# A change to a kernel

A Trainium2 kernel in raw Bass. Each change is traced through the code before it is run; then its result is given, and at the end why.

## The inputs

The reference program's inputs, by name, type and shape:

~~~text
x: float32 [6250, 256]
src: int32 [100000]
dst: int32 [100000]
edge_attr_3: float32 [100000, 3]
L0_gnn_W: float32 [256, 256]
L0_gnn_a_src: float32 [8, 32]
L0_gnn_a_dst: float32 [8, 32]
L0_gnn_edge_W: float32 [256, 3]
L0_gnn_edge_b: float32 [256]
L0_gnn_bias: float32 [256]
L0_mix_w_norm1: float32 [256]
L0_mix_w_qkv: float32 [256, 768]
L0_mix_w_out: float32 [256, 256]
L0_mix_b_out: float32 [256]
L0_mix_w_norm2: float32 [256]
L0_ffn_Wg: float32 [8, 256]
L0_ffn_bg: float32 [8]
L0_ffn_W1: float32 [8, 1024, 256]
L0_ffn_b1: float32 [8, 1024]
L0_ffn_W2: float32 [8, 256, 1024]
L0_ffn_b2: float32 [8, 256]
~~~

## The kernel

This version passes the check below. Parts that the changes do not touch are left out, as marked.

~~~python
from contextlib import ExitStack
import numpy as np
import concourse.bass as bass
from concourse import mybir
ALU = mybir.AluOpType
ACT = mybir.ActivationFunctionType
AX = mybir.AxisListType
F32 = mybir.dt.float32
BF16 = mybir.dt.bfloat16
I32 = mybir.dt.int32
P = 128
D = 256
KC = D // P
HEADS = 8
HD = D // HEADS
N = 6250
NT = 50
# ... lines 18 to 29 left out
SG = 4
# ... lines 31 to 34 left out
ATT_EPS = 1e-6
class Steps:
    def __init__(self, base=0):
        self.base, self.n = base, 0
# ... lines 39 to 57 stand in the diff
        block = ctx.enter_context(nc.Block())
        @block.gpsimd
        def _(pool):
            step = Steps()
            nc.gpsimd.memset(c.ident[:], 0.0).then_inc(pool_step, 1)
            pool.wait_ge(pool_step, step.last())
            nc.gpsimd.affine_select(out=c.ident[:], in_=c.ident[:], compare_op=ALU.not_equal, fill=1.0,
                                    base=0, pattern=[[-1, P]], channel_multiplier=1).then_inc(pool_step, 1)
            pool.wait_ge(pool_step, step.last())
            nc.gpsimd.tensor_copy(c.ident16[:], c.ident[:])
            nc.gpsimd.memset(c.ones[:], 1.0)
            nc.gpsimd.memset(c.minus_half[:], -0.5)
            nc.gpsimd.iota(c.lane16[:], [[1, P]], base=0, channel_multiplier=0,
                           allow_small_or_imprecise_dtypes=True)
def fold_weights(nc, c, W, WT, a_src, a_dst, w_norm1, w_qkv, wall):
    with ExitStack() as ctx:
        sb = lambda name, shape, dt=F32: ctx.enter_context(nc.sbuf_tensor(name, shape, dt))
        sem = semaphores(nc, ctx)
# ... lines 76 to 80 left out
        block = ctx.enter_context(nc.Block())
        @block.sync
        def _(sp):
            sp.dma_start(w_rows[:], W.rearrange("(c p) k -> p c k", p=P)).then_inc(weights_in, 16)
            sp.dma_start(wall[:, :, 0:D], WT.rearrange("(c p) n -> p c n", p=P)).then_inc(weights_in, 16)
            qkv = w_qkv.rearrange("(c p) n -> p c n", p=P)
            sp.dma_start(wall[:, :, COL_QK:COL_QK + 2 * D], qkv[:, :, 0:2 * D]).then_inc(weights_in, 16)
            sp.dma_start(wall[:, :, COL_V:COL_V + D], qkv[:, :, 2 * D:3 * D]).then_inc(weights_in, 16)
            sp.dma_start(norm1[:], w_norm1.rearrange("(c p) -> p c", p=P),
                         allow_slow_non_contiguous=True).then_inc(weights_in, 16)
            sp.wait_ge(att_zero, 1)
            for h in range(HEADS):
                rows = slice(HD * h % P, HD * h % P + HD)
                for j, a in enumerate((a_dst, a_src)):
                    sp.dma_start(att[rows, HD * h // P, j * HEADS + h:j * HEADS + h + 1],
                                 a[h, :].rearrange("(d o) -> d o", o=1),
                                 allow_slow_non_contiguous=True).then_inc(att_in, 16)
        @block.vector
        def _(dve):
            nc.vector.memset(att[:], 0.0).then_inc(att_zero, 1)
            dve.wait_ge(weights_in, 5 * 16)
            for k in range(KC):
                nc.vector.tensor_scalar(wall[:, k, COL_V:COL_S], wall[:, k, COL_V:COL_S], norm1[:, k:k + 1], None,
                                        ALU.mult).then_inc(scaled, 1)
            dve.wait_ge(folded, 1)
            nc.vector.tensor_copy(wall[:, :, COL_S:WALL], c.ps[0][:, 0:KC * 2 * HEADS].rearrange("p (k n) -> p k n", k=KC))
        @block.tensor
        def _(pe):
            pe.wait_ge(weights_in, 5 * 16)
            pe.wait_ge(att_in, 16 * 2 * HEADS)
            for k in range(KC):
                for m in range(KC):
                    last = nc.tensor.matmul(c.ps[0][:, k * 2 * HEADS:(k + 1) * 2 * HEADS],
                                            w_rows[:, m, k * P:(k + 1) * P], att[:, m, :],
                                            start=(m == 0), stop=(m == KC - 1))
            last.then_inc(folded, 1)
def wait_apart(eng, sem, value, passed):
    eng.wait_ge(sem, value)
    if not isinstance(value, int):
        eng.sem_inc(passed, 1)
def again(t, k):
    return not isinstance(t, int) or t >= k
def pipeline(eng, n, stages, unroll=2):
    far = max(lag for lag, _ in stages)
    def turn(T, r, j):
# ... lines 126 to 138 left out
def row_norms(nc, c, x, x_all, mean, rstd, r1):
    with ExitStack() as ctx:
        sb = lambda name, shape, dt=F32: ctx.enter_context(nc.sbuf_tensor(name, shape, dt))
        sem = semaphores(nc, ctx)
        CH = 5
# ... lines 144 to 146 left out
        x_in = [sem(f"x_in{n}") for n in range(CH)]
        step_sem, var_ready, rstd_ready, ms_ready = sem("norm_step"), sem("var_ready"), sem("rstd_ready"), sem("ms_ready")
        block = ctx.enter_context(nc.Block())
        @block.sync
        def _(sp):
            for n in range(CH):
                sp.dma_start(x_all[:, n * CT:(n + 1) * CT, :],
                             x[n * CT * P:(n + 1) * CT * P, :].rearrange("(t p) d -> p t d", p=P)).then_inc(x_in[n], 16)
        @block.vector
        def _(dve):
# ... lines 157 to 160 left out
            for n in range(CH):
                dve.wait_ge(x_in[n], 16)
# ... lines 163 to 181 left out
        def _(pool):
            power = c.minus_half[:].broadcast_to([P, NT])
            pool.wait_ge(var_ready, 2)
            nc.gpsimd.tensor_tensor(rstd[:], half[:], power, ALU.pow).then_inc(rstd_ready, 1)
            pool.wait_ge(ms_ready, 1)
            nc.gpsimd.tensor_tensor(r1[:], ms[:], power, ALU.pow)
def project_nodes(nc, c, x_all, mean, rstd, r1, wall, hparts, htab, stab, qtab, xntab):
    with ExitStack() as ctx:
        sb = lambda name, shape, dt=F32: ctx.enter_context(nc.sbuf_tensor(name, shape, dt))
        sem = semaphores(nc, ctx)
        R = 4
        xn, xT = sb("xn", [P, R, D]), sb("xT", [P, R, D])
# ... lines 194 to 198 left out
        xT_made, xT_ready, proj_made = sem("xT_made"), sem("xT_ready"), sem("proj_made")
# ... lines 200 to 206 left out
        block = ctx.enter_context(nc.Block())
        xT_ps = [c.ps[b][:, 0:D] for b in (0, 1)]
# ... lines 209 to 213 left out
        at = lambda buf, t: buf[:, bass.ds(t, 1)]
        @block.sync
        def _(sp):
            def store_xn(t, s, i):
                sp.wait_ge(xn_ready, t + 1)
                sp.dma_start(xntab[bass.ds(t * P, P), :], xn[:, s, :]).then_inc(xn_out[s], 16)
            def store(t, s, i):
# ... lines 221 to 233 left out
        def _(dve):
            def normalise(t, s, i):
                if again(t, R):
                    dve.wait_ge(xT_made, t - R + 1)
                    dve.wait_ge(xn_out[s], 16 * i)
                nc.vector.tensor_scalar(xn[:, s, :], at(x_all, t).rearrange("p o n -> p (o n)"),
                                        at(mean, t), at(rstd, t), ALU.subtract, ALU.mult).then_inc(xn_ready, 1)
# ... lines 241 to 285 left out
        def _(act):
            def copy_xT(t, s, i):
# ... lines 288 to 328 left out
def mix_nodes(nc, c, x, bias, w_out, b_out, w_norm2, qtab, xntab, ytab):
    with ExitStack() as ctx:
        sb = lambda name, shape, dt=F32: ctx.enter_context(nc.sbuf_tensor(name, shape, dt))
        sem = semaphores(nc, ctx)
        wo = sb("wo", [P, KC, D])
        rows_in = sb("rows_in", [P, 3, D])
        kv, mix, ksum = sb("kv", [P, KC, P]), sb("mix", [P, KC, D]), sb("ksum", [P, D])
        q, xn, xt = sb("q2", [P, 2, D]), sb("xn2", [P, 2, D]), sb("xt2", [P, 2, D])
        prod, qz = sb("prod", [P, 2, D]), sb("qz", [P, 2, D])
# ... lines 338 to 345 left out
        y_out = [sem(f"y_out{s}") for s in range(2)]
        prod_ready, dve_step = sem("prod_ready"), sem("dve_step3")
# ... lines 348 to 350 left out
        hb_ready, y_ready = sem("hb_ready"), sem("y_ready")
        block = ctx.enter_context(nc.Block())
# ... lines 353 to 359 left out
        def _(sp):
# ... lines 361 to 364 left out
            def load(t, s, i):
# ... lines 366 to 368 left out
                for buf, table in ((q, qtab), (xn, xntab), (xt, x)):
                    sp.dma_start(buf[:, s, :], table[bass.ds(t * P, P), :]).then_inc(tile_in[s], 16)
            def store(t, s, i):
                sp.wait_ge(y_ready, t + 1)
                sp.dma_start(ytab[bass.ds(t * P, P), :], y[:, s, :]).then_inc(y_out[s], 16)
            pipeline(sp, NT, [(0, load), (3, store)])
            for s in range(2):
                sp.wait_ge(y_out[s], 16 * (NT // 2))
        @block.gpsimd
        def _(pool):
            pool.wait_ge(setup_in, 4 * 16)
            pool.wait_ge(mix_ready, 1)
            def sums(t, s, i):
# ... lines 382 to 384 left out
                nc.gpsimd.tensor_tensor(prod[:, s, :], q[:, s, :], ksum[:], ALU.mult).then_inc(prod_ready, 1)
                nc.gpsimd.tensor_tensor(xn[:, s, :], xn[:, s, :], rows_in[:, 1, :], ALU.add)
                nc.gpsimd.tensor_tensor(xt[:, s, :], xt[:, s, :], rows_in[:, 0, :], ALU.add).then_inc(biased, 1)
            def norm(t, s, i):
                pool.wait_ge(h_ready, t + 1)
                if again(t, 2):
                    pool.wait_ge(y_ready, t - 1)
                    pool.wait_ge(y_out[s], 16 * i)
# ... lines 393 to 402 left out
        def _(dve):
# ... lines 404 to 412 left out
            def weigh(t, s, i):
                dve.wait_ge(prod_ready, t + 1)
                nc.vector.tensor_reduce(den[:, s, :], heads(prod[:, s, :]), AX.X, ALU.add).then_inc(dve_step, 1)
# ... lines 416 to 422 left out
                nc.vector.tensor_tensor(heads(qz[:, s, :]), heads(q[:, s, :]),
                                        z[:, s, :].unsqueeze(2).broadcast_to([P, HEADS, HD]),
                                        ALU.mult).then_inc(qz_ready, 1)
            def add_residual(t, s, i):
                dve.wait_ge(att_made, t + 1)
                if again(t, 2):
                    dve.wait_ge(y_ready, t - 1)
# ... lines 430 to 432 left out
            def finish(t, s, i):
# ... lines 434 to 438 left out
                nc.vector.tensor_tensor(y[:, s, :], y[:, s, :], h[:, s, :], ALU.add).then_inc(y_ready, 1)
# ... lines 440 to 466 left out
        def _(act):
            def copy_qT(t, s, i):
                act.wait_ge(qT_made, t + 1)
                if again(t, 2):
                    act.wait_ge(att_made, t - 1)
                nc.scalar.copy(qT[:, s, :], qT_ps[s]).then_inc(qT_ready, 1)
            def squares(t, s, i):
                act.wait_ge(h_ready, t + 1)
                if again(t, 2):
                    act.wait_ge(r2_ready, t - 1)
                nc.scalar.activation(junk[:, s, :], h[:, s, :], ACT.Square,
                                     accum_out=ss[:, s:s + 1]).then_inc(ss_ready, 1)
            pipeline(act, NT, [(0, copy_qT), (1, squares)])
def plan_steps(nc, c, dst_t, src_t, attr_t, edge_w, wparts, dl, src, keys, blocks, block_row,
               attr_parts):
    with ExitStack() as ctx:
        sb = lambda name, shape, dt=F32: ctx.enter_context(nc.sbuf_tensor(name, shape, dt))
        sem = semaphores(nc, ctx)
# ... lines 485 to 488 left out
        count = sb("count", [P, NT])
# ... lines 490 to 499 left out
        block_i, tiles_i = sb("block_i", [P, SG], I32), sb("tiles_i", [P, SG, 2], I32)
        first_node = sb("first_node", [P, SG])
        dst_i, src_i = sb("dst_i", [P, 2 * SG, P], I32), sb("src_i", [P, 2 * SG, P], I32)
        dst_f, src_f = sb("dst_f", [P, 2 * SG, P]), sb("src_f", [P, 2 * SG, P])
        own = sb("own", [P, 2 * SG, P])
        attr = sb("attr", [P, 2 * SG, 4 * P])
        rest = sb("attr_rest", [P, 4 * P])
        split = sb("split", [P, SG, 3, 4, 2 * P], BF16)
# ... lines 508 to 515 stand in the diff
        @block.sync
        def _(sp):
            sp.dma_start(all_i[:], dst_t.rearrange("(p r) e -> p (r e)", p=COUNT_P)).then_inc(loaded, 16)
            sp.dma_start(ew[:], edge_w).then_inc(loaded, 16)
# ... lines 520 to 524 left out
            sp.wait_ge(blocks_ready, 1)
# ... lines 526 to 528 left out
            sp.dma_start(block_row[:], blocks).then_inc(stored, 16)
            for g in range(SG):
                sp.wait_ge(split_ready, g + 1)
# ... lines 532 to 537 left out
        def _(pool):
            nc.gpsimd.iota(pid[:], [[P, SG]], base=0, channel_multiplier=1,
                           allow_small_or_imprecise_dtypes=True).then_inc(iota_ready, 1)
            pool.wait_ge(tiles_ready, 1)
            for g in range(SG):
                for e in range(2):
                    at = bass.IndirectOffsetOnAxis(ap=tiles_i[:, g, e:e + 1], axis=0)
                    j = 2 * g + e
                    nc.gpsimd.indirect_dma_start(dst_i[:, j, :], None, dst_t, at).then_inc(tables_in, 16)
                    nc.gpsimd.indirect_dma_start(src_i[:, j, :], None, src_t, at).then_inc(tables_in, 16)
                    nc.gpsimd.indirect_dma_start(attr[:, j, :], None, attr_t, at).then_inc(attr_in, 16)
        @block.vector
        def _(dve):
# ... lines 551 to 592 left out
            dve.wait_ge(iota_ready, 1)
# ... lines 594 to 607 left out
            V.tensor_copy(block_i[:], block_f[:]).then_inc(blocks_ready, 1)
            done(V.tensor_copy(tiles_i[:, :, 0], tile_f[:]))
            done(V.tensor_scalar(tile_f[:], tile_f[:], 1.0, None, ALU.add))
            V.tensor_copy(tiles_i[:, :, 1], tile_f[:]).then_inc(tiles_ready, 1)
            done(V.tensor_scalar(first_node[:], block_f[:], float(P), None, ALU.mult))
            dve.wait_ge(tables_in, 4 * SG * 16)
            done(V.tensor_copy(dst_f[:], dst_i[:]))
            V.tensor_copy(src_f[:], src_i[:]).then_inc(fields_ready, 1)
            for g in range(SG):
# ... lines 617 to 622 left out
                V.scalar_tensor_tensor(out=own_g, in0=dst_g, scalar=first_node[:, g:g + 1], in1=own_g,
                                       op0=ALU.add, op1=ALU.mult).then_inc(fields_ready, 1)
# ... lines 625 to 631 left out
            dve.wait_ge(attr_in, 2 * SG * 16)
            for g in range(SG):
# ... lines 634 to 642 left out
                dve.sem_inc(split_ready, 1)
        @block.tensor
        def _(pe):
            pe.wait_ge(counted, NT)
            nc.tensor.matmul(c.ps[0][:, 0:NT], c.ones[0:COUNT_P, :], part[:], start=True, stop=True
                             ).then_inc(summed, 1)
            pe.wait_ge(fields_ready, 1 + SG)
            for g in range(SG):
                if g >= 2:
                    pe.wait_ge(taken, g - 1)
                for j, field in enumerate((dst_f, src_f, own)):
                    for e in range(2):
                        last = nc.tensor.transpose(c.ps[1 + 3 * (g % 2) + j][:, e * P:(e + 1) * P],
                                                   field[:, 2 * g + e, :], c.ident[:])
                last.then_inc(turned, 1)
QUAD = 4
# ... lines 659 to 678 stand in the diff
            sem("enc_made"), sem("enc_ready"), sem("hdst_made"), sem("eprod_ready"))
        red_ready, sum_step, alpha_ready = sem("red_ready"), sem("sum_step"), sem("alpha_ready")
        block = ctx.enter_context(nc.Block())
        turn_ps = [c.ps[b][:, :].bitcast(BF16).rearrange("p (k e) -> p k e", k=TILES) for b in (0, 1)]
        enc_ps, hdst_ps = [c.ps[2], c.ps[3]], [c.ps[4], c.ps[5]]
        sdst_ps = [c.ps[b][:, 0:TILES * HEADS] for b in (6, 7)]
        @block.sync
        def _(sp):
            def load(q, s, i):
                if again(q, 2):
                    sp.wait_ge(enc_made, QUAD * (q - 1))
                for j in range(3):
                    sp.dma_start(att[12 * j:12 * j + 12, s, :],
                                 attr_parts[:, bass.ds(q * QUAD, QUAD), :].rearrange("c p e -> c (p e)")
                                 ).then_inc(att_in[s], 16)
            pipeline(sp, NQ, [(0, load)])
# ... lines 695 to 703 stand in the diff
                for k in range(TILES):
# ... lines 705 to 711 stand in the diff
                pe.wait_ge(onehot_ready, q + 1)
                if again(q, 2):
                    pe.wait_ge(onehotT_ready, q - 1)
                for k in range(TILES):
# ... lines 716 to 722 stand in the diff
                    pe.wait_ge(alpha_ready, q - 1)
                for k in range(QUAD):
                    u, b = q * QUAD + k, k % 2
                    if again(u, 2):
                        pe.wait_ge(enc_ready, u - 1)
# ... lines 728 to 732 left out
                    if again(u, 2):
                        pe.wait_ge(prod_ready, u - 1)
                    rows = lambda j, lo, hi: hparts[:, bass.ds(blk[k], 1), j, lo:hi].rearrange("p o n -> p (o n)")
                    for e in range(2):
                        t = 2 * k + e
                        for j in range(3):
                            nc.tensor.matmul(hdst_ps[b][:, e * D:(e + 1) * D], onehotT[:, s, t, :], rows(j, 0, D),
                                             start=(j == 0), stop=(j == 2))
                        for j in range(3):
# ... lines 742 to 748 stand in the diff
                act.wait_ge(turned, q + 1)
                if again(q, 2):
                    act.wait_ge(hdst_made, QUAD * (q - 1))
                nc.scalar.copy(onehotT[:, s, :, :], turn_ps[s]).then_inc(onehotT_ready, 1)
            def relu(q, s, i):
                for k in range(QUAD):
                    u, b = q * QUAD + k, k % 2
                    act.wait_ge(enc_made, u + 1)
# ... lines 757 to 763 stand in the diff
            def onehots(q, s, i):
                if again(q, 2):
# ... lines 766 to 797 stand in the diff
FAR = 1e30
assert RC * RANGES == 2 * NS
def softmax_numerators(nc, c, keys, alpha, a, key, cross):
    with ExitStack() as ctx:
        sb = lambda name, shape, dt=F32: ctx.enter_context(nc.sbuf_tensor(name, shape, dt))
        sem = semaphores(nc, ctx)
# ... lines 804 to 813 left out
        block = ctx.enter_context(nc.Block())
# ... lines 815 to 873 left out
        def _(dve):
# ... lines 875 to 923 left out
            V.tensor_tensor(a, a, top[:], ALU.mult).then_inc(exp_ready, 1)
def sum_messages(nc, c, htab, dl, src, block_row, alpha, acc):
    with ExitStack() as ctx:
        sb = lambda name, shape, dt=F32: ctx.enter_context(nc.sbuf_tensor(name, shape, dt))
# ... lines 928 to 934 stand in the diff
        block = ctx.enter_context(nc.Block())
        SB = 4
        sum_ps = [c.ps[b][:, 0:HX] for b in range(SB)]
        @block.gpsimd
        def _(pool):
            def gather(q, s, i):
                if again(q, 2):
                    pool.wait_ge(rows_in[s], 16 * TILES * i)
                    pool.wait_ge(sums_made, QUAD * (q - 1))
                nc.gpsimd.tensor_copy(stage[:, s, :], src[:, bass.ds(q * QUAD, QUAD), :].rearrange(
                    "p n e -> p (n e)")).then_inc(staged, 1)
                wait_apart(pool, staged, q + 1, c.passed)
                for k in range(TILES):
                    nc.gpsimd.indirect_dma_start(
                        msg[:, s, k, :], None, htab,
                        bass.IndirectOffsetOnAxis(ap=stage[:, s, k:k + 1], axis=0)).then_inc(rows_in[s], 16)
            pipeline(pool, NQ, [(0, gather)])
        @block.vector
        def _(dve):
            V = nc.vector
            V.memset(acc, 0.0).then_inc(acc_ready, 1)
            def weigh(q, s, i):
                if again(q, 2):
                    dve.wait_ge(sums_made, QUAD * (q - 1))
                for k in range(TILES):
                    last = V.tensor_scalar(
                        onehot[:, s, k, :], c.lane16[:],
                        dl[:, bass.ds(q * QUAD + k // 2, 1), k % 2:k % 2 + 1].rearrange("p a b -> p (a b)"),
                        None, ALU.is_equal)
                last.then_inc(onehot_ready, 1)
                dve.wait_ge(rows_in[s], 16 * TILES * (i + 1))
                for k in range(QUAD):
                    m = msg[:, s, 2 * k:2 * k + 2, :].rearrange("p e (h d) -> p (e h) d", h=HEADS)
                    w = alpha[:, bass.ds((q * QUAD + k) * 2 * HEADS, 2 * HEADS)]
# ... lines 969 to 975 stand in the diff
                    dve.wait_ge(sums_made, u + 1)
                    dve.wait_ge(acc_ready, u + 1)
                    V.tensor_tensor(rows, sum_ps[k % SB], rows, ALU.add).then_inc(acc_ready, 1)
            pipeline(dve, NQ, [(0, weigh), (1, accumulate)])
# ... lines 980 to 998 left out
EXPERTS = 8
HIDDEN = 1024
HIC = HIDDEN // P
TOPK = 2
MT = (TOPK * N + EXPERTS * (P - 1)) // P
BW = HIDDEN + D
def finish_nodes(nc, c, acc, ytab, x1tab, gate_w, gate_b, biases, normed, scores, bias_parts):
    with ExitStack() as ctx:
        sb = lambda name, shape, dt=F32: ctx.enter_context(nc.sbuf_tensor(name, shape, dt))
        sem = semaphores(nc, ctx)
        gw, gb = sb("gw", [P, KC, EXPERTS]), sb("gb", [P, EXPERTS])
        bias, bias_rest = sb("bias", [EXPERTS, BW]), sb("bias_rest", [EXPERTS, BW])
# ... lines 1011 to 1016 left out
        y_in = [sem(f"y7_in{s}") for s in range(2)]
# ... lines 1018 to 1021 left out
        block = ctx.enter_context(nc.Block())
# ... lines 1023 to 1025 left out
        at = lambda buf, t: buf[:, bass.ds(t, 1), :].rearrange("p o n -> p (o n)")
        @block.sync
        def _(sp):
            sp.dma_start(gw[:], gate_w.rearrange("(c p) n -> p c n", p=P)).then_inc(consts_in, 16)
            sp.dma_start(gb[:], gate_b.rearrange("(o d) -> o d", o=1).broadcast_to([P, EXPERTS])).then_inc(consts_in, 16)
            sp.dma_start(bias[:], biases).then_inc(consts_in, 16)
            def load(t, s, i):
                if again(t, 2):
                    sp.wait_ge(x1_ready, t - 1)
                sp.dma_start(y[:, s, :], ytab[bass.ds(t * P, P), :]).then_inc(y_in[s], 16)
            def store(t, s, i):
                sp.wait_ge(x1_ready, t + 1)
                sp.dma_start(x1tab[bass.ds(t * P, P), :], x1[:, s, :]).then_inc(x1_out[s], 16)
# ... lines 1039 to 1065 left out
        def _(dve):
            V = nc.vector
            def add_graph(t, s, i):
# ... lines 1069 to 1073 left out
                V.tensor_tensor(heads(part[:, s, :]), heads(acc[:, bass.ds(t, 1), 0:D].rearrange("p o n -> p (o n)")),
                                rec[:, s, :].unsqueeze(2).broadcast_to([P, HEADS, HD]), ALU.mult).then_inc(dve_step, 1)
                dve.wait_ge(dve_step, 4 * t + 3)
                dve.wait_ge(y_in[s], 16 * (i + 1))
# ... lines 1078 to 1084 left out
            def norm(t, s, i):
# ... lines 1086 to 1089 left out
                V.tensor_scalar(fixed[:, s, :], x1[:, s, :], mv[:, s, 0:1], rstd[:, s:s + 1],
                                ALU.subtract, ALU.mult).then_inc(normed_ready, 1)
# ... lines 1092 to 1099 left out
        def _(pe):
            pe.wait_ge(consts_in, 48)
            def turn(t, s, i):
# ... lines 1103 to 1119 left out
        def _(act):
            def copy_nT(t, s, i):
                act.wait_ge(turned, t + 1)
                if again(t, 2):
                    act.wait_ge(gate_made, t - 1)
                nc.scalar.copy(nT[:, s, :], nT_ps[s]).then_inc(nT_ready, 1)
            pipeline(act, NN, [(0, copy_nT)])
def route(nc, c, scores, normed, xs, probs, slots, expert_row):
    with ExitStack() as ctx:
        sb = lambda name, shape, dt=F32: ctx.enter_context(nc.sbuf_tensor(name, shape, dt))
        sem = semaphores(nc, ctx)
        zeros = sb("zeros", [P, D])
        top, at = sb("top8", [P, NN, 8]), sb("at8", [P, NN, 8], mybir.dt.uint32)
# ... lines 1133 to 1138 left out
        both16, before = sb("both16", [P, NN * EXPERTS], BF16), sb("before", [P, P], BF16)
        ones16 = sb("ones16", [P, P], BF16)
        place, total, running = (sb(n, [P, NN, EXPERTS]) for n in ("place", "total", "running"))
        nrows, ntiles, tend, tstart = (sb(n, [P, EXPERTS]) for n in ("nrows", "ntiles", "tend", "tstart"))
        ntiles_i = sb("ntiles_i", [P, EXPERTS], I32)
        zero = sb("zero8", [P, NN])
        tile_id, passed = sb("tile_id", [P, MT]), sb("passed", [P, MT, EXPERTS])
        expert_f = sb("expert_f", [P, MT])
        slot_f = sb("slot_f", [P, TOPK, NN])
# ... lines 1148 to 1155 stand in the diff
            sp.wait_ge(iota_ready, 1)
            sp.dma_start(xs.rearrange("(p r) d -> p r d", p=P),
                         zeros[:].unsqueeze(1).broadcast_to([P, MT, D])).then_inc(zeroed, 16)
        @block.gpsimd
        def _(pool):
            nc.gpsimd.memset(zeros[:], 0.0).then_inc(iota_ready, 1)
# ... lines 1162 to 1165 left out
            nc.gpsimd.memset(ones16[:], 1.0).then_inc(iota_ready, 1)
            pool.wait_ge(iota_ready, 2)
            nc.gpsimd.affine_select(out=before[:], in_=ones16[:], compare_op=ALU.is_gt, fill=0.0, base=0,
                                    pattern=[[1, P]], channel_multiplier=-1).then_inc(iota_ready, 1)
            pool.wait_ge(slots_ready, 1)
            pool.wait_ge(zeroed, 16)
            for t in range(NN):
                rows = P if t < LAST else LAST_ROWS
                for j in range(TOPK):
                    nc.gpsimd.indirect_dma_start(
                        xs, bass.IndirectOffsetOnAxis(ap=slots[0:rows, j, t:t + 1], axis=0),
                        normed[0:rows, t, :], None).then_inc(scattered, 16)
            pool.wait_ge(scattered, 16 * TOPK * NN)
        @block.scalar
        def _(act):
            act.wait_ge(gap_ready, 1)
            nc.scalar.activation(gap[:], gap[:], ACT.Exp).then_inc(exp_ready, 1)
        @block.tensor
        def _(pe):
            pe.wait_ge(both_ready, 1)
            pe.wait_ge(iota_ready, 3)
            nc.tensor.matmul(c.ps[0][:, 0:NN * EXPERTS], before[:], both16[:], start=True, stop=True)
            nc.tensor.matmul(c.ps[1][:, 0:NN * EXPERTS], ones16[:], both16[:], start=True, stop=True
                             ).then_inc(ranked, 1)
        @block.vector
        def _(dve):
# ... lines 1192 to 1207 left out
            dve.wait_ge(iota_ready, 3)
# ... lines 1209 to 1216 left out
            V.tensor_copy(both16[:], both[:].rearrange("p t e -> p (t e)")).then_inc(both_ready, 1)
            dve.wait_ge(ranked, 1)
# ... lines 1219 to 1237 left out
            V.tensor_copy(slots[:], slot_f[:]).then_inc(slots_ready, 1)
            done(V.tensor_tensor(passed[:], tstart[:].unsqueeze(1).broadcast_to([P, MT, EXPERTS]),
                                 tile_id[:].unsqueeze(2).broadcast_to([P, MT, EXPERTS]), ALU.is_le))
            done(V.tensor_reduce(expert_f[:], passed[:], AX.X, ALU.add))
            done(V.tensor_scalar(expert_f[:], expert_f[:], -1.0, None, ALU.add))
            V.tensor_copy(expert_row[:], expert_f[0:1, :])
def run_experts(nc, c, xs, ys, w1t, w2t, bias_parts, expert_row):
    with ExitStack() as ctx:
        sb = lambda name, shape, dt=F32: ctx.enter_context(nc.sbuf_tensor(name, shape, dt))
        sem = semaphores(nc, ctx)
# ... lines 1248 to 1259 stand in the diff
        xT_ps = [c.ps[0][:, 0:D], c.ps[7][:, 0:D]]
        h_ps, hT_ps = [c.ps[1], c.ps[2]], [c.ps[3], c.ps[4]]
        y_ps = [c.ps[5][:, 0:D], c.ps[6][:, 0:D]]
        @block.sync
        def _(sp):
            for e in range(EXPERTS):
                sp.dma_start(w1[:, e], w1t[e].rearrange("(c p) n -> p c n", p=P)).then_inc(weights_in, 16)
# ... lines 1267 to 1281 stand in the diff
            pe.wait_ge(ones_ready, 1)
            def turn_x(t, s, i):
                pe.wait_ge(x_in[s], 16 * (i + 1))
# ... lines 1285 to 1291 stand in the diff
            def hidden(t, s, i):
                e = expert(t)
                pe.wait_ge(xT_ready, t + 1)
                for n in range(2):
                    lo = n * 512
# ... lines 1297 to 1303 stand in the diff
                                     bias[:, bass.ds(e, 1), lo:lo + 512].rearrange("p o n -> p (o n)"),
                                     start=False, stop=True).then_inc(h_made, 1)
            def turn_h(t, s, i):
                for n in range(2):
# ... lines 1308 to 1310 left out
                    for k in range(4):
                        lo = (4 * n + k) * P
                        last = nc.tensor.transpose(hT_ps[n][:, k * P:(k + 1) * P], h[:, lo:lo + P], c.ident[:])
                    last.then_inc(hT_made, 1)
            def output(t, s, i):
                e = expert(t)
                if again(t, 2):
                    pe.wait_ge(y_ready, t - 1)
# ... lines 1319 to 1344 stand in the diff
            def copy_hT(t, s, i):
                for n in range(2):
                    dve.wait_ge(hT_made, 2 * t + n + 1)
                    if again(t, 1):
                        dve.wait_ge(y_made, t)
# ... lines 1350 to 1359 stand in the diff
        sem = semaphores(nc, ctx)
# ... lines 1361 to 1367 stand in the diff
        rows = lambda t: P if t < LAST else LAST_ROWS
        @block.sync
        def _(sp):
            for t in range(NN + 1):
                if t < NN:
                    if t >= R:
                        sp.wait_ge(out_done[t % R], 16 * (t // R))
                    sp.dma_start(x1[0:rows(t), t % R, :], x1tab[t * P:t * P + rows(t), :]).then_inc(x1_in[t % R], 16)
                if t >= 1:
                    o = t - 1
                    sp.wait_ge(x1_in[o % R], 16 * (o // R + 1))
                    sp.wait_ge(summed, o + 1)
                    sp.dma_start(out[o * P:o * P + rows(o), :], x1[0:rows(o), o % R, :]).then_inc(out_done[o % R], 16)
            for s in range(R):
                sp.wait_ge(out_done[s], 16 * len(range(s, NN, R)))
        @block.gpsimd
        def _(pool):
            for t in range(NN):
                if t >= R:
                    pool.wait_ge(summed, t - R + 1)
                    pool.wait_ge(y_in[t % R], 32 * (t // R))
                for j in range(TOPK):
                    nc.gpsimd.indirect_dma_start(
                        y[0:rows(t), t % R, j, :], None, ys,
                        bass.IndirectOffsetOnAxis(ap=slots[0:rows(t), j, t:t + 1], axis=0)).then_inc(y_in[t % R], 16)
        @block.vector
        def _(dve):
            for t in range(NN):
                s, r = t % R, rows(t)
                dve.wait_ge(x1_in[s], 16 * (t // R + 1))
                dve.wait_ge(y_in[s], 32 * (t // R + 1))
                for j, sem_ in enumerate((first, summed)):
                    if j == 1:
                        dve.wait_ge(first, t + 1)
                    nc.vector.scalar_tensor_tensor(out=x1[0:r, s, :], in0=y[0:r, s, j, :],
                                                   scalar=probs[0:r, j, t:t + 1], in1=x1[0:r, s, :],
                                                   op0=ALU.mult, op1=ALU.add).then_inc(sem_, 1)
class Shared:
    pass
def build(nc, io):
    with ExitStack() as ctx:
        sb = lambda name, shape, dt=F32: ctx.enter_context(nc.sbuf_tensor(name, shape, dt))
        dram = lambda name, shape, dt=F32: nc.dram_tensor(name, shape, dt, kind="Internal").ap()
        c = Shared()
        c.ps = [ctx.enter_context(nc.psum_tensor(f"bank{b}", [P, 512], F32)) for b in range(8)]
# ... lines 1413 to 1418 stand in the diff
        qtab, xntab = dram("qtab", [NP, D]), dram("xntab", [NP, D])
        ytab = dram("ytab", [NP, D])
        build_constants(nc, c)
        block_row = sb("block_row", [1, SG * P], I32)
        probs, slots = sb("probs", [P, TOPK, NN]), sb("slots", [P, TOPK, NN], I32)
        expert_row = sb("expert_row", [1, MT], I32)
        edge_ctx = ctx.enter_context(ExitStack())
        sb = lambda name, shape, dt=F32: edge_ctx.enter_context(nc.sbuf_tensor(name, shape, dt))
        dl, src, keys = sb("dl", [P, NS, 2]), sb("src", [P, NS, 2], I32), sb("keys", [P, NS, 2])
        blocks = dram("blocks", [1, SG * P], I32)
# ... lines 1429 to 1495 left out
~~~

## The check

Each version is built for the chip and then run in the instruction-level simulator with its race detector on. The run must end, and the outputs must be finite and agree with the reference within bounds. A version can fail by a data race, a semaphore race, a deadlock, NaN or inf, wrong values, a read of memory that it has not written, or a refusal by the build. The simulator fills memory that was never written with NaN and refuses most reads of bytes that still belong to an earlier tile.

## Change 1, to the kernel above

~~~diff
--- before.py
+++ after.py
@@ -39,19 +39,23 @@
     def last(self):
         self.n += 1
         return self.base + self.n
+def clear_after(nc, ctx, used):
+    def clear():
+        with nc.Block() as block:
+            @block.gpsimd
+            def _(pool):
+                for s in used:
+                    pool.sem_clear(s)
+    ctx.callback(clear)
 def semaphores(nc, ctx):
     made = []
     def sem(name):
         made.append(ctx.enter_context(nc.semaphore(name)))
         return made[-1]
-    def clear():
-        with nc.Block() as block:
-            @block.gpsimd
-            def _(pool):
-                for s in made:
-                    pool.sem_clear(s)
-    ctx.callback(clear)
+    clear_after(nc, ctx, made)
     return sem
+def gather_semaphores(c, n):
+    return [c.gathered.pop() for _ in range(n)]
 def build_constants(nc, c):
     with ExitStack() as ctx:
         pool_step = semaphores(nc, ctx)("pool_step")
@@ -508,8 +512,9 @@
         ew, ew_rest = sb("ew", [4, D]), sb("ew_rest", [4, D])
         ew_parts = sb("ew_parts", [4, 3, D], BF16)
         loaded, step_sem, counted, summed = sem("loaded"), sem("plan_step"), sem("counted"), sem("summed")
-        tiles_ready, blocks_ready, tables_in = sem("tiles_ready"), sem("blocks_ready"), sem("tables_in")
-        iota_ready, attr_in, split_ready = sem("iota_ready"), sem("attr_in"), sem("split_ready")
+        tiles_ready, blocks_ready = sem("tiles_ready"), sem("blocks_ready")
+        tables_in, attr_in = gather_semaphores(c, 2)
+        iota_ready, split_ready = sem("iota_ready"), sem("split_ready")
         fields_ready, turned, taken, stored = sem("fields_ready"), sem("turned"), sem("taken"), sem("stored")
         ew_ready, wparts_in = sem("ew_ready"), sem("wparts_in")
         block = ctx.enter_context(nc.Block())
@@ -659,20 +664,22 @@
 TILES = 2 * QUAD
 NQ = NS // QUAD
 assert NS % QUAD == 0
-def load_blocks(eng, block_row, q):
-    return [eng.value_load(block_row[0:1, bass.ds(q * QUAD + k, 1)], min_val=0, max_val=NT - 1)
-            for k in range(QUAD)]
+def load_blocks(nc, eng, block_row, q):
+    _, blocks = nc.values_load_multi_w_load_instructions(block_row[0:1, bass.ds(q * QUAD, QUAD)], engines=[eng],
+                                                         min_val=0, max_val=NT - 1)
+    return blocks
 def score_edges(nc, c, wparts, hparts, stab, attr_parts, dl, src, block_row, alpha):
     with ExitStack() as ctx:
         sb = lambda name, shape, dt=F32: ctx.enter_context(nc.sbuf_tensor(name, shape, dt))
         sem = semaphores(nc, ctx)
         att = sb("att_cols", [36, 2, QUAD * 2 * P], BF16)
         onehot, onehotT = sb("onehot", [P, 2, TILES, P], BF16), sb("onehotT", [P, 2, TILES, P], BF16)
-        stage, ssrc = sb("src_stage", [P, 2, TILES], I32), sb("ssrc", [P, 2, TILES, HEADS])
+        R = 4
+        stage, ssrc = sb("src_stage", [P, R, TILES], I32), sb("ssrc", [P, R, TILES, HEADS])
         enc, prod = sb("enc", [P, 2, 2 * D]), sb("eprod", [P, 2, 2 * D])
         red = sb("red", [P, 2, TILES, HEADS])
         att_in = [sem(f"attr_in{s}") for s in range(2)]
-        ssrc_in = [sem(f"ssrc_in{s}") for s in range(2)]
+        ssrc_in = gather_semaphores(c, R)
         staged, onehot_ready, turned, onehotT_ready = (
             sem("staged"), sem("onehot_ready"), sem("onehot_turned"), sem("onehotT_ready"))
         enc_made, enc_ready, hdst_made, prod_ready = (
@@ -695,9 +702,9 @@
         @block.gpsimd
         def _(pool):
             def gather(q, s, i):
-                if again(q, 2):
+                if again(q, R):
                     pool.wait_ge(ssrc_in[s], 16 * TILES * i)
-                    pool.wait_ge(alpha_ready, q - 1)
+                    pool.wait_ge(alpha_ready, q - R + 1)
                 nc.gpsimd.tensor_copy(stage[:, s, :], src[:, bass.ds(q * QUAD, QUAD), :].rearrange(
                     "p n e -> p (n e)")).then_inc(staged, 1)
                 wait_apart(pool, staged, q + 1, c.passed)
@@ -705,7 +712,7 @@
                     nc.gpsimd.indirect_dma_start(
                         ssrc[:, s, k, :], None, stab,
                         bass.IndirectOffsetOnAxis(ap=stage[:, s, k:k + 1], axis=0)).then_inc(ssrc_in[s], 16)
-            pipeline(pool, NQ, [(0, gather)])
+            pipeline(pool, NQ, [(0, gather)], R)
         @block.tensor
         def _(pe):
             def turn(q, s, i):
@@ -716,7 +723,7 @@
                     last = nc.tensor.transpose(turn_ps[s][:, k, :], onehot[:, s, k, :], c.ident16[:])
                 last.then_inc(turned, 1)
             def expand(q, s, i):
-                blk = load_blocks(pe, block_row, q)
+                blk = load_blocks(nc, mybir.EngineType.PE, block_row, q)
                 pe.wait_ge(att_in[s], 48 * (i + 1))
                 pe.wait_ge(onehotT_ready, q + 1)
                 if again(q, 2):
@@ -742,7 +749,7 @@
                             last = nc.tensor.matmul(sdst_ps[s][:, t * HEADS:(t + 1) * HEADS], onehotT[:, s, t, :],
                                                     rows(j, D, HX), start=(j == 0), stop=(j == 2))
                     last.then_inc(hdst_made, 1)
-            pipeline(pe, NQ, [(0, turn), (1, expand)])
+            pipeline(pe, NQ, [(1, expand), (0, turn)])
         @block.scalar
         def _(act):
             def copy_onehotT(q, s, i):
@@ -757,7 +764,7 @@
                     if again(u, 2):
                         act.wait_ge(prod_ready, u - 1)
                     nc.scalar.activation(enc[:, b, :], enc_ps[b][:], ACT.Relu).then_inc(enc_ready, 1)
-            pipeline(act, NQ, [(0, copy_onehotT), (1, relu)])
+            pipeline(act, NQ, [(1, relu), (0, copy_onehotT)])
         @block.vector
         def _(dve):
             V = nc.vector
@@ -766,32 +773,36 @@
                     dve.wait_ge(turned, q - 1)
                 for k in range(TILES):
                     last = V.tensor_scalar(
-                        onehot[:, s, k, :], c.lane16[:],
+                        onehot[:, s % 2, k, :], c.lane16[:],
                         dl[:, bass.ds(q * QUAD + k // 2, 1), k % 2:k % 2 + 1].rearrange("p a b -> p (a b)"),
                         None, ALU.is_equal)
                 last.then_inc(onehot_ready, 1)
             def score(q, s, i):
-                for k in range(QUAD):
-                    u, b = q * QUAD + k, k % 2
-                    dve.wait_ge(enc_ready, u + 1)
-                    dve.wait_ge(hdst_made, u + 1)
-                    if again(u, 2):
-                        dve.wait_ge(red_ready, u - 1)
-                    V.tensor_tensor(prod[:, b, :], hdst_ps[b][:], enc[:, b, :], ALU.mult).then_inc(prod_ready, 1)
-                    dve.wait_ge(prod_ready, u + 1)
-                    V.tensor_reduce(red[:, s, 2 * k:2 * k + 2, :],
-                                    prod[:, b, :].rearrange("p (e h d) -> p e h d", e=2, h=HEADS), AX.X, ALU.add
-                                    ).then_inc(red_ready, 1)
+                for k in range(QUAD + 1):
+                    if k < QUAD:
+                        u, b = q * QUAD + k, k % 2
+                        dve.wait_ge(enc_ready, u + 1)
+                        dve.wait_ge(hdst_made, u + 1)
+                        if again(u, 2):
+                            dve.wait_ge(red_ready, u - 1)
+                        V.tensor_tensor(prod[:, b, :], hdst_ps[b][:], enc[:, b, :], ALU.mult).then_inc(prod_ready, 1)
+                    if k > 0:
+                        u, b = q * QUAD + k - 1, (k - 1) % 2
+                        dve.wait_ge(prod_ready, u + 1)
+                        V.tensor_reduce(red[:, s % 2, 2 * k - 2:2 * k, :],
+                                        prod[:, b, :].rearrange("p (e h d) -> p e h d", e=2, h=HEADS), AX.X, ALU.add
+                                        ).then_inc(red_ready, 1)
+            def close(q, s, i):
                 dve.wait_ge(red_ready, QUAD * (q + 1))
-                r = red[:, s, :, :].rearrange("p k h -> p (k h)")
-                V.tensor_tensor(r, sdst_ps[s], r, ALU.add).then_inc(sum_step, 1)
+                r = red[:, s % 2, :, :].rearrange("p k h -> p (k h)")
+                V.tensor_tensor(r, sdst_ps[s % 2], r, ALU.add).then_inc(sum_step, 1)
                 dve.wait_ge(sum_step, 2 * q + 1)
                 dve.wait_ge(ssrc_in[s], 16 * TILES * (i + 1))
                 V.tensor_tensor(r, r, ssrc[:, s, :, :].rearrange("p k h -> p (k h)"), ALU.add).then_inc(sum_step, 1)
                 dve.wait_ge(sum_step, 2 * q + 2)
                 V.scalar_tensor_tensor(out=alpha[:, bass.ds(q * TILES * HEADS, TILES * HEADS)], in0=r, scalar=0.2,
                                        in1=r, op0=ALU.mult, op1=ALU.max).then_inc(alpha_ready, 1)
-            pipeline(dve, NQ, [(0, onehots), (1, score)])
+            pipeline(dve, NQ, [(2, close), (0, onehots), (1, score)], R)
 RANGES = P // HEADS
 RC = 2 * NS // RANGES
 RL = RC * P
@@ -928,7 +939,7 @@
         sem = semaphores(nc, ctx)
         onehot = sb("onehot32", [P, 2, TILES, P])
         stage, msg = sb("src_stage2", [P, 2, TILES], I32), sb("msg", [P, 2, TILES, D])
-        rows_in = [sem(f"msg_in{s}") for s in range(2)]
+        rows_in = gather_semaphores(c, 2)
         staged, onehot_ready, msg_ready, sums_made = (
             sem("staged2"), sem("onehot32_ready"), sem("msg_ready"), sem("sums_made"))
         acc_ready = sem("acc_ready")
@@ -969,7 +980,7 @@
                     V.tensor_tensor(m, m, w.unsqueeze(2).broadcast_to([P, 2 * HEADS, HD]), ALU.mult
                                     ).then_inc(msg_ready, 1)
             def accumulate(q, s, i):
-                blk = load_blocks(dve, block_row, q)
+                blk = load_blocks(nc, mybir.EngineType.DVE, block_row, q)
                 for k in range(QUAD):
                     u = q * QUAD + k
                     rows = acc[:, bass.ds(blk[k], 1), :].rearrange("p o n -> p (o n)")
@@ -1148,8 +1159,8 @@
         picked = sb("picked", [P, NN, EXPERTS])
         iota_ready, step_sem, zeroed, gap_ready, exp_ready = (
             sem("route_iota"), sem("route_step"), sem("xs_zeroed"), sem("gap_ready"), sem("exp8_ready"))
-        both_ready, ranked, slots_ready, scattered = (
-            sem("both_ready"), sem("ranked"), sem("slots_ready"), sem("scattered"))
+        both_ready, ranked, slots_ready = sem("both_ready"), sem("ranked"), sem("slots_ready")
+        scattered, = gather_semaphores(c, 1)
         block = ctx.enter_context(nc.Block())
         @block.sync
         def _(sp):
@@ -1248,12 +1259,13 @@
         w1, w2 = sb("w1", [P, EXPERTS, KC, HIDDEN]), sb("w2", [P, EXPERTS, HIC, D])
         bias = sb("bias_rows", [3, EXPERTS, BW], BF16)
         ones16 = sb("ones3", [3, P], BF16)
-        x, xT = sb("x9", [P, 2, D]), sb("x9T", [P, 2, D])
+        R = 4
+        x, xT = sb("x9", [P, R, D]), sb("x9T", [P, 2, D])
         h, hT = sb("h9", [P, HIDDEN]), sb("h9T", [P, HIDDEN])
-        y = sb("y9", [P, 2, D])
+        y = sb("y9", [P, R, D])
         weights_in, ones_ready = sem("experts_in"), sem("ones3_ready")
-        x_in = [sem(f"x9_in{s}") for s in range(2)]
-        y_out = [sem(f"y9_out{s}") for s in range(2)]
+        x_in = [sem(f"x9_in{s}") for s in range(R)]
+        y_out = [sem(f"y9_out{s}") for s in range(R)]
         xT_made, xT_ready, h_made, h_ready = sem("x9T_made"), sem("x9T_ready"), sem("h9_made"), sem("h9_ready")
         hT_made, hT_ready, y_made, y_ready = sem("h9T_made"), sem("h9T_ready"), sem("y9_made"), sem("y9_ready")
         block = ctx.enter_context(nc.Block())
@@ -1267,15 +1279,15 @@
                 sp.dma_start(w2[:, e], w2t[e].rearrange("(c p) n -> p c n", p=P)).then_inc(weights_in, 16)
             sp.dma_start(bias[:], bias_parts).then_inc(weights_in, 16)
             def load(t, s, i):
-                if again(t, 2):
-                    sp.wait_ge(xT_made, t - 1)
+                if again(t, R):
+                    sp.wait_ge(xT_made, t - R + 1)
                 sp.dma_start(x[:, s, :], xs[bass.ds(t * P, P), :]).then_inc(x_in[s], 16)
             def store(t, s, i):
                 sp.wait_ge(y_ready, t + 1)
                 sp.dma_start(ys[bass.ds(t * P, P), :], y[:, s, :]).then_inc(y_out[s], 16)
-            pipeline(sp, MT, [(0, load), (2, store)])
-            for s in range(2):
-                sp.wait_ge(y_out[s], 16 * ((MT + 1 - s) // 2))
+            pipeline(sp, MT, [(0, load), (R - 1, store)], R)
+            for s in range(R):
+                sp.wait_ge(y_out[s], 16 * len(range(s, MT, R)))
         @block.tensor
         def _(pe):
             pe.wait_ge(weights_in, 16 * (2 * EXPERTS + 1))
@@ -1285,7 +1297,7 @@
                 if again(t, 2):
                     pe.wait_ge(xT_ready, t - 1)
                 for k in range(KC):
-                    last = nc.tensor.transpose(xT_ps[s][:, k * P:(k + 1) * P], x[:, s, k * P:(k + 1) * P], c.ident[:])
+                    last = nc.tensor.transpose(xT_ps[s % 2][:, k * P:(k + 1) * P], x[:, s, k * P:(k + 1) * P], c.ident[:])
                 last.then_inc(xT_made, 1)
             def expert(t):
                 return pe.value_load(expert_row[0:1, bass.ds(t, 1)], min_val=0, max_val=EXPERTS - 1)
@@ -1297,7 +1309,7 @@
                     if again(t, 1):
                         pe.wait_ge(h_ready, 2 * t - 1 + n)
                     for k in range(KC):
-                        nc.tensor.matmul(h_ps[n][:], xT[:, s, k * P:(k + 1) * P],
+                        nc.tensor.matmul(h_ps[n][:], xT[:, s % 2, k * P:(k + 1) * P],
                                          w1[:, bass.ds(e, 1), k, lo:lo + 512].rearrange("p o n -> p (o n)"),
                                          start=(k == 0), stop=False)
                     nc.tensor.matmul(h_ps[n][:], ones16[:],
@@ -1319,26 +1331,26 @@
                 for k in range(HIC):
                     if k % 4 == 0:
                         pe.wait_ge(hT_ready, 2 * t + k // 4 + 1)
-                    nc.tensor.matmul(y_ps[s], hT[:, k * P:(k + 1) * P],
+                    nc.tensor.matmul(y_ps[s % 2], hT[:, k * P:(k + 1) * P],
                                      w2[:, bass.ds(e, 1), k, :].rearrange("p o n -> p (o n)"),
                                      start=(k == 0), stop=False)
-                nc.tensor.matmul(y_ps[s], ones16[:], bias[:, bass.ds(e, 1), HIDDEN:BW].rearrange("p o n -> p (o n)"),
+                nc.tensor.matmul(y_ps[s % 2], ones16[:], bias[:, bass.ds(e, 1), HIDDEN:BW].rearrange("p o n -> p (o n)"),
                                  start=False, stop=True).then_inc(y_made, 1)
-            pipeline(pe, MT, [(0, turn_x), (2, turn_h), (1, hidden), (2, output)])
+            pipeline(pe, MT, [(0, turn_x), (2, turn_h), (1, hidden), (2, output)], R)
         @block.scalar
         def _(act):
             def copy_xT(t, s, i):
                 act.wait_ge(xT_made, t + 1)
                 if again(t, 2):
                     act.wait_ge(h_made, 2 * (t - 1))
-                nc.scalar.copy(xT[:, s, :], xT_ps[s]).then_inc(xT_ready, 1)
+                nc.scalar.copy(xT[:, s % 2, :], xT_ps[s % 2]).then_inc(xT_ready, 1)
             def relu(t, s, i):
                 for n in range(2):
                     act.wait_ge(h_made, 2 * t + n + 1)
                     if again(t, 1):
                         act.wait_ge(hT_made, 2 * t - 1 + n)
                     nc.scalar.activation(h[:, n * 512:(n + 1) * 512], h_ps[n][:], ACT.Relu).then_inc(h_ready, 1)
-            pipeline(act, MT, [(0, copy_xT), (1, relu)])
+            pipeline(act, MT, [(0, copy_xT), (1, relu)], R)
         @block.vector
         def _(dve):
             nc.vector.memset(ones16[:], 1.0).then_inc(ones_ready, 1)
@@ -1350,10 +1362,10 @@
                     nc.vector.tensor_copy(hT[:, n * 512:(n + 1) * 512], hT_ps[n][:]).then_inc(hT_ready, 1)
             def copy_y(t, s, i):
                 dve.wait_ge(y_made, t + 1)
-                if again(t, 2):
+                if again(t, R):
                     dve.wait_ge(y_out[s], 16 * i)
-                nc.vector.tensor_copy(y[:, s, :], y_ps[s]).then_inc(y_ready, 1)
-            pipeline(dve, MT, [(0, copy_hT), (0, copy_y)])
+                nc.vector.tensor_copy(y[:, s, :], y_ps[s % 2]).then_inc(y_ready, 1)
+            pipeline(dve, MT, [(0, copy_hT), (0, copy_y)], R)
 def combine(nc, c, x1tab, ys, probs, slots, out):
     with ExitStack() as ctx:
         sb = lambda name, shape, dt=F32: ctx.enter_context(nc.sbuf_tensor(name, shape, dt))
@@ -1361,7 +1373,7 @@
         R = 3
         x1, y = sb("x1_last", [P, R, D]), sb("y_last", [P, R, TOPK, D])
         x1_in = [sem(f"x1_in{s}") for s in range(R)]
-        y_in = [sem(f"y_in{s}") for s in range(R)]
+        y_in = gather_semaphores(c, R)
         out_done = [sem(f"out_done{s}") for s in range(R)]
         first, summed = sem("first_added"), sem("both_added")
         block = ctx.enter_context(nc.Block())
@@ -1413,6 +1425,7 @@
         c.ident, c.ident16 = sb("ident", [P, P]), sb("ident16", [P, P], BF16)
         c.ones = sb("ones", [P, P])
         c.minus_half = sb("minus_half", [P, 1])
+        c.gathered = [ctx.enter_context(nc.semaphore(f"gathered{s}")) for s in range(16)]
         c.passed = ctx.enter_context(nc.semaphore("passed"))
         c.lane16 = sb("lane16", [P, P], BF16)
         htab, stab = dram("htab", [NP, D]), dram("stab", [NP, HEADS])
~~~

### Trace

1. The hunks in order.
- `clear_after` is factored out of `semaphores`, and `gather_semaphores` pops from `c.gathered`.
- `plan_steps`: `tables_in` and `attr_in` come from that list.
- `load_blocks` becomes one multi-value load.
- `score_edges`: `stage` and `ssrc` grow from 2 to R = 4 slots, with 4 gather semaphores and pool unroll 4. PE and ACT stage orders are swapped. DVE indexes `onehot`, `red` and `sdst_ps` by `s % 2`, `score` is skewed by one unit, and the tail becomes `close` at lag 2.
- `sum_messages`: `rows_in` is popped, and `load_blocks` is called for DVE.
- `route`: `scattered` is popped.
- `run_experts`: `x`, `y`, `x_in` and `y_out` get 4 slots. `xT`, `xT_ps` and `y_ps` use `s % 2`. Unroll is 4 everywhere.
- `combine`: `y_in` is popped.
- `build`: 16 `gathered` semaphores.

2. Semaphore supply. The pops are 2 + 4 + 2 + 1 + 3 = 12 out of 16, so the list never runs empty in the printed calls. Each popped semaphore has one owner and starts unused. Could a missing clear matter? A clear matters only when a later stage reuses the number; these stay allocated in the `ctx` of `build`, where `passed` also lives. No wait reads a stale count. `clear_after(nc, ctx, made)` passes the same list object that `sem` fills later, so the clear loop still sees every other semaphore. `scattered, = gather_semaphores(c, 1)` unpacks one element correctly. Of the 256 semaphores on the core some are reserved; the 16 standing ones, `passed` and one stage's couple of dozen fit.

3. `plan_steps` counts. There are 8 values of j with two DMAs each on `tables_in`: 16 * 16 = 256 = `4 * SG * 16`. `attr_in`: 8 * 16 = 128 = `2 * SG * 16`. Both agree.

4. `load_blocks`. Four int32 cells `block_row[0:1, bass.ds(q * QUAD, QUAD)]` are read, and `_, blocks` is indexed `blk[0..3]`. Bounds 0..NT-1 match the old ones. PE passes `EngineType.PE` for use on PE, and DVE its own. The builder call's return shape is not printed, so this remains a residual risk. The register count per call is four values, as with the old list.

5. Pool in `score_edges`. Trips q = 0..3 have no wait. q = 4 has s = 0, i = 1: it waits `ssrc_in[0] >= 128` (gather 0 landed, so `stage[0]` is free) and `alpha_ready >= 1` (`close(0)` finished reading `ssrc[0]`). q = 9: s = 1, i = 2, `ssrc_in[1] >= 256`, `alpha_ready >= 6`, so `close(5)` is done. Right slot, right count. May two gathers mix counts on one semaphore? `close(q)` waits `16 * TILES * (i + 1)` before incrementing `alpha_ready`, and gather q + 4 needs that increment. The full count is awaited, which is what the Trainium skill's DMA page demands.

6. DVE turn T runs `close(T-2)`, `onehots(T)`, `score(T-1)`.
- `score` by hand at q = 0: k = 0 multiplies u = 0; k = 1 multiplies u = 1, then reduces 0 after `prod_ready >= 1`; k = 2 waits `red_ready >= 1` (reduce 0 done), overwrites `prod[0]`, then reduces 1 into `red[0, 2:4]`; k = 4 only reduces 3 into `red[0, 6:8]`.
- For q = 1, k = 0: u = 4 waits `red_ready >= 3`, reduces 0..2, already issued.
- Slices `2k-2:2k` cover 0..8.

7. Is `red` overwritten early? `score(q)` in turn q + 1 writes `red[q % 2]`. `close(q-2)` ran in turn q on the same engine. Its final read is an earlier instruction in DVE's strict FIFO queue. Several waiting instructions stand between: `score(q)` first needs `hdst_made >= 4q + 1`, and `expand(q)` itself waits `alpha_ready >= q - 1`, which is the increment on that very read. That closes the overwrite with a semaphore.

8. `sdst_ps`. PE's unroll of 2 gives bank 6 + q % 2. DVE's s is q % 4, and `s % 2` gives the same bank. `close(q)` waits `red_ready >= 4(q+1)`, hence every `hdst_made` of q, whose last matmul is the `sdst` one. While it reads bank 6 + q % 2, `expand(q+1)` writes the other bank. `expand(q+2)` waits `alpha_ready >= q + 1`, which `close(q)` brings. So no bank is shared at once, and the collision warned of by the PSUM page does not arise. `hdst_ps` is guarded by `prod_ready >= u - 1`, unaffected by the skew.

9. Does the new order form a cycle?
- PE turn T: `expand(T-1)`, then `turn(T)`. ACT turn T: `relu(T-1)`, then `copy_onehotT(T)`.
- T = 0: DVE onehots 0, PE turn 0, ACT copy 0.
- T = 1: DVE onehots 1, then score 0. PE expand 0 needs `onehotT_ready >= 1`, present. ACT relu 0 follows `enc_made`. Units 0..3 exchange, with unit 2 on PE and ACT needing product 0. Then PE turn 1 and ACT copy 1.
- T = 2: DVE close 0 (`red_ready >= 4`), onehots 2 (`turned >= 1`), score 1. PE expand 1 runs.
- T = 3: expand 2 needs `alpha_ready >= 1`, given by close 0 in DVE turn 2.
- Middle, T = 20: expand 19 needs `alpha_ready >= 18`, from close 17 in DVE turn 19. That turn's score 18 needs expand 18, PE turn 19.
- Always an earlier step, so there is no cycle. The drain ends with `close(NQ-1)`, provided by the lag.

10. `onehot` and `onehotT`. `onehots(q)` waits `turned >= q - 1`, the transpose of q - 2. `copy_onehotT(q)` waits `hdst_made >= 4(q-1)`, the end of expand q - 2. Neither depends on the stage order. The body of `pipeline` is left out; existing calls with lag 3 at unroll 2 need slots computed modulo the unroll, which lag 2 at unroll 4 also needs.

11. `run_experts`, SP.
- Turn T: `load(T)`, `store(T-3)`. load 4 waits `xT_made >= 1`; load 50 waits `xT_made >= 47`, tile 46 transposed, slot 2 for both.
- Could x semaphores mix? PE waits `x_in[s]` before that transpose, so no.
- `copy_y(4)` waits `y_out[0] >= 16`, store 0, in SP turn 3, whose load 3 waits nothing. `copy_y(50)` needs store 46 in SP turn 49; load 49 needs `xT_made >= 46`, long past. No cycle.
- MT = 13516 // 128 = 105. The final waits are 27, 26, 26, 26 stores, sum 105. t = 104: s = 0, i = 26, stores 0..100 are 26, so 416 is reachable.

12. The two-slot parts. `xT_ps[t % 2]` is guarded by `xT_ready >= t - 1`, `xT[t % 2]` by `h_made >= 2(t-1)`, `y_ps[t % 2]` by `y_ready >= t - 1`. Every printed use carries `% 2`, so no index reaches 2 or 3 on a two-element list. PE's four-way unroll doubles its `value_load` calls per body, eight in all; the register limit is not given.

13. Space. w1 65536 + w2 65536 + bias 20480 + ones 256 + x 4096 + xT 2048 + h 4096 + hT 4096 + y 4096 = 170240 bytes, about 166 KiB, with small constants outside, against 208 KiB usable. `score_edges` grows by 64 + 512 bytes.

14. `sum_messages`, `route` and `combine` only change where the semaphore comes from. Counts remain, for example `32 * (t // R)` with three slots in `combine`.

15. Weighing. No race, cycle or wrong index was found. The riskiest new access is `close` reading `sdst_ps[s % 2]` and `red` one turn later. It is closed by PE's `pe.wait_ge(alpha_ready, q - 1)` together with `dve.wait_ge(red_ready, QUAD * (q + 1))`. What remains is the builder: the multi-value load and registers under the larger unroll. The forecast is a pass.

Verdict before the run: it passes the check (chance of passing: 80 in 100).

### Result

The version passed the check.

## Why change 1 passed

A near version failed with a semaphore race:

~~~text
SemaphoreRace: Pool (I-6214) drains, which waits for semaphore $100 gathered0 to reach 3840, the software DGE's count for the DMAs it queued on it, but the semaphore is at 3584 after being decremented or cleared without a dma_reset: on hardware Pool is still waiting (dma_reset the semaphore before clearing it).
~~~

From that version to this one (the hunks that bear on the fault; 3 others are left out):

~~~diff
--- before.py
+++ after.py
@@ -55,7 +55,6 @@
     clear_after(nc, ctx, made)
     return sem
-def gather_semaphores(nc, ctx, c, n):
-    clear_after(nc, ctx, c.gathered[:n])
-    return c.gathered[:n]
+def gather_semaphores(c, n):
+    return [c.gathered.pop() for _ in range(n)]
 def build_constants(nc, c):
     with ExitStack() as ctx:
@@ -515,5 +514,5 @@
         loaded, step_sem, counted, summed = sem("loaded"), sem("plan_step"), sem("counted"), sem("summed")
         tiles_ready, blocks_ready = sem("tiles_ready"), sem("blocks_ready")
-        tables_in, attr_in = gather_semaphores(nc, ctx, c, 2)
+        tables_in, attr_in = gather_semaphores(c, 2)
         iota_ready, split_ready = sem("iota_ready"), sem("split_ready")
         fields_ready, turned, taken, stored = sem("fields_ready"), sem("turned"), sem("taken"), sem("stored")
@@ -681,5 +680,5 @@
         red = sb("red", [P, 2, TILES, HEADS])
         att_in = [sem(f"attr_in{s}") for s in range(2)]
-        ssrc_in = gather_semaphores(nc, ctx, c, R)
+        ssrc_in = gather_semaphores(c, R)
         staged, onehot_ready, turned, onehotT_ready = (
             sem("staged"), sem("onehot_ready"), sem("onehot_turned"), sem("onehotT_ready"))
@@ -1427,5 +1426,5 @@
         c.ones = sb("ones", [P, P])
         c.minus_half = sb("minus_half", [P, 1])
-        c.gathered = [ctx.enter_context(nc.semaphore(f"gathered{s}")) for s in range(4)]
+        c.gathered = [ctx.enter_context(nc.semaphore(f"gathered{s}")) for s in range(16)]
         c.passed = ctx.enter_context(nc.semaphore("passed"))
         c.lane16 = sb("lane16", [P, P], BF16)
~~~

The easiest thing to break was the life of the semaphores that Pool's gathers increment. `return [c.gathered.pop() for _ in range(n)]` gives each semaphore to one stage, and nothing printed clears it. The printed calls pop 2 + 4 + 2 + 1 + 3 = 12 of the 16.

The near version returned `c.gathered[:n]`, the same first semaphores for every stage, and registered `clear_after(nc, ctx, c.gathered[:n])`. There `gathered0` was first `tables_in`, raised to `4 * SG * 16` = 256 and cleared, and then `ssrc_in[0]`. The message wants 3840 and finds 3584; the gap is exactly 256. The remaining 3584 is 28 gathers of `16 * TILES` = 128, so the drain likely belongs to `score_edges`. The message names no stage.

The deciding rule comes from the message: the software DGE's count keeps running over a clear that has no dma_reset, and Pool's drain waits for it.

The kernel before the change also cleared its gather semaphores, but each stage created its own through `sem(...)`, so no stage queued gathers on one object after its clear. That this protected it is likely; how a released semaphore's count is treated is not printed.

The trace in hindsight. The forecast was right. Step 2 decided it: "Each popped semaphore has one owner and starts unused", and 12 of 16 recounts correctly. It asked only whether a missing clear leaves a stale count for a wait. It did not see that clearing and then reusing would break Pool's drain, so the real risk was closed by the right line for part of the reason.

Two sentences are too broad. Step 14 says that `sum_messages` changes only where its semaphore comes from, but its `load_blocks` call on DVE also becomes the multi-value load, as steps 1 and 4 say. Step 5 says that trips q = 0..3 have no wait, but `wait_apart(pool, staged, q + 1, c.passed)` runs on every trip; only the two slot waits are skipped. Neither bears on the forecast. Recounts hold: 256 and 128 in step 3, `alpha_ready >= 6` at q = 9, MT = 105 with 27 + 26 + 26 + 26 stores, and 170240 bytes.

Step 10 rests on the left-out body of `pipeline`, and step 4 on the builder's return shape. Steps 12 and 13 leave the register limit and outside buffers open. The pass settles these for build and simulator; the chip is not run.

To carry over. When semaphores raised by Pool's gathers are shared or moved between stages, check whether any is cleared and then used again: by the message, the software DGE's count survives a clear without a dma_reset. One uncleared semaphore per use, with the pops counted against the list, avoids this.
